# A change to a kernel

A Trainium2 kernel in raw Bass. Each change is traced through the code before it is run; then its result is given, and at the end why.

## The inputs

From the reference program:

~~~python
kernel_name = 'mk_conv_preact_d4_conv_nchw256_r4_29c0bb'
~~~

The reference program's inputs, by name, type and shape:

~~~text
x: float32 [16, 64, 16, 16]
L0_conv_od1_ca: float32 [16, 64]
L0_conv_od1_fs: float32 [64, 16]
L0_conv_od1_fc: float32 [64, 16]
L0_conv_od1_ff: float32 [64, 16]
L0_conv_od1_fw: float32 [64, 16]
L0_conv_od1_sp: float32 [1, 64, 3, 3]
L0_conv_od1_W: float32 [64, 64]
L0_conv_bn1_g: float32 [64]
L0_conv_bn1_b: float32 [64]
L0_conv_bn1_m: float32 [64]
L0_conv_bn1_v: float32 [64]
L0_conv_od2_ca: float32 [16, 64]
L0_conv_od2_fs: float32 [64, 16]
L0_conv_od2_fc: float32 [64, 16]
L0_conv_od2_ff: float32 [128, 16]
L0_conv_od2_fw: float32 [128, 16]
L0_conv_od2_sp: float32 [1, 64, 3, 3]
L0_conv_od2_W: float32 [128, 64]
L0_conv_bn2_g: float32 [128]
L0_conv_bn2_b: float32 [128]
L0_conv_bn2_m: float32 [128]
L0_conv_bn2_v: float32 [128]
L0_conv_proj_w: float32 [64, 128]
L0_conv_bn3_g: float32 [64]
L0_conv_bn3_b: float32 [64]
L0_conv_bn3_m: float32 [64]
L0_conv_bn3_v: float32 [64]
L0_conv_ca_w1: float32 [4, 64]
L0_conv_ca_w2: float32 [64, 4]
L0_conv_sa_w: float32 [1, 2, 7, 7]
L1_conv_Wk: float32 [64, 64]
L1_conv_bk: float32 [64]
L1_conv_Wq: float32 [64, 64]
L1_conv_bq: float32 [64]
L1_conv_Wv: float32 [64, 64]
L1_conv_bv: float32 [64]
L1_conv_Wr: float32 [64, 64]
L1_conv_br: float32 [64]
L1_conv_w_dw: float32 [64, 2]
L2_conv_W3: float32 [64, 64, 3, 3]
L2_conv_W1: float32 [64, 64]
L2_conv_b: float32 [64, 8]
L3_conv_w_qk: float32 [128, 64]
L3_conv_qk_g: float32 [128]
L3_conv_qk_b: float32 [128]
L3_conv_qk_m: float32 [128]
L3_conv_qk_v: float32 [128]
L3_conv_w_v: float32 [64, 64]
L3_conv_v_g: float32 [64]
L3_conv_v_b: float32 [64]
L3_conv_v_m: float32 [64]
L3_conv_v_v: float32 [64]
L3_conv_w_pe: float32 [64, 1, 5, 5]
L3_conv_pe_g: float32 [64]
L3_conv_pe_b: float32 [64]
L3_conv_pe_m: float32 [64]
L3_conv_pe_v: float32 [64]
L3_conv_w_proj: float32 [64, 64]
L3_conv_pr_g: float32 [64]
L3_conv_pr_b: float32 [64]
L3_conv_pr_m: float32 [64]
L3_conv_pr_v: float32 [64]
~~~

## The kernel

This version passes the check below. Parts that the changes do not touch are left out, as marked.

~~~python
from contextlib import ExitStack
import numpy as np
import concourse.bass as bass
from concourse import mybir
P = 128
C = 64
NB = 16
NP = NB // 2
W = 16
HW = W * W
CH = NP // 2
NG = NP // 2
GB = 2 * NG
NK = HW // P
HEADS = 8
HD = C // HEADS
AREA = 4
AP_ = HW // AREA
NT = NP * AREA
MASKED = -1e30
# ... lines 21 to 27 stand in the diff
          ("Wk", 128), ("Wq", 128), ("Wv", 128), ("Wr", 128), ("bv_row", 128), ("bq_row", 128), ("w0_row", 128),
          ("w1_row", 128),
          ("W3", 9 * 128), ("Wc", 128),
          ("qW", 128), ("kW", 128), ("vW", 128), ("pW", 128)]
BN1, BN2, BN3, BNQ, BNK, BNV, BNPE, BNPR = range(8)
PE_HALF = 8
NBN = 10
PARAM = [("g", NBN), ("b", NBN), ("m", NBN), ("v", NBN), ("bk", 1), ("br", 1), ("w0", 1), ("hb", 8), ("pe", 25), ("pe4", 10)]
def places(table):
    at, out = 0, {}
    for name, n in table:
        out[name] = (at, at + n)
# ... lines 40 to 50 stand in the diff
         + [(n, 1) for n in ("ctx", "gate", "taps", "conv", "sum", "spread")]
         + [("y2", 0), ("y3", 0), ("y2", 1), ("y3", 1), ("mlp1",), ("mlp2",), ("h4T", 0), ("h4T", 1), ("conv7",),
            ("add", 0), ("add", 1)]
         + [("norm", 1), ("in1", 0), ("in1", 1), ("pyramid",), ("levels", 0), ("levels", 1), ("levels_T", 0),
            ("levels_T", 1), ("scores1", 0), ("scores1", 1), ("mix", 0), ("mix", 1), ("out1", 0), ("out1", 1)]
         + [("norm", 2), ("het", 0), ("het", 1)])
# ... lines 57 to 76 left out
def program(nc, x_in, const_in, shift_in, weight_in, param_in, out):
# ... lines 78 to 81 left out
    X_AXIS = mybir.AxisListType.X
# ... lines 83 to 87 left out
    with ExitStack() as ctx:
        def sb(name, cols, dt=F32):
            return ctx.enter_context(nc.sbuf_tensor(name, [P, cols], dt))[:, :]
# ... lines 91 to 93 left out
        def bank(n, a=0, b=512):
            return psum[:, n * 512 + a:n * 512 + b]
        X = sb("X", NP * HW).rearrange("p (t n) -> p t n", t=NP)
# ... lines 97 to 100 left out
        def cst(name):
            return const[:, const_at[name][0]:const_at[name][1]]
# ... lines 103 to 106 left out
        ident = cst("ident")
# ... lines 108 to 111 left out
        v_pad = sb("v_pad", NP * 400).rearrange("p (t y x) -> p t y x", t=NP, y=20)
        w4 = sb("w4", 2 * 5 * 32).rearrange("p (h x o) -> p h x o", h=2, x=5)
        small_bytes = [0]
        small = sb("small", 1200)
# ... lines 116 to 119 left out
        bn_s, bn_t, bn_ve = sm(NBN), sm(NBN), sm(NBN)
# ... lines 121 to 130 left out
        mlp_s, cag = sm(NP), sm(NP)
        sT = sm(2 * NK * NB).rearrange("p (c k i) -> p c k i", c=2, k=NK)
        kmax, kbias, ksum, krec = sm(NP), sm(NP), sm(NP), sm(NP)
        lmax, lbias = ([sm(NP) for _ in range(3)] for _ in range(2))
        lsum, lrec = (sm(3 * NP).rearrange("p (t s) -> p t s", t=NP) for _ in range(2))
        pe_w, pe4_w = sm(25), sm(10)
# ... lines 137 to 143 stand in the diff
        def take(cols):
            used[0] += cols
            assert used[0] <= AREA_COLS, used[0]
            return region[:, used[0] - cols:used[0]]
# ... lines 148 to 180 left out
        e_lT = [tokens_of_pairs() for _ in range(3)]
        att = pairs(384, "p (t s c) -> p t s c", s=3)
        ctxT = pairs(128)
        mix, mix2 = e_l[0], e_l[1]
# ... lines 185 to 202 stand in the diff
            sem(n) for n in ("pairavg_loaded", "const_loaded", "param_loaded", "w_early", "w_late", "shift_loaded"))
        stored = [sem(f"stored{r}") for r in range(4)]
        v4_ready = [sem(f"v4_ready{r}") for r in range(2)]
        names = ("half_ready bn_ve_ready bn_pow_ready bias_ready bn_ready row_ready zero_ready zero3_ready diag_ready pe4_ready hetw_ready "
                 "xmean_ready y1_mm h1_ready y2_mm h2_ready y3_mm h3_ready max_ready mean_ready mlp1_mm mlp1_ready "
                 "mlp2_mm cag_ready h4_ready h4T_mm sT_part sT_ready conv7_mm map3_ready map3_mm  "
                 "k_mm  kbias_ready ek_ready ekT_mm ekT_ready xT_mm xT_ready vT_mm vT_ready qT_mm ql_ready "
# ... lines 210 to 216 stand in the diff
        (half_ready, bn_ve_ready, bn_pow_ready, bias_ready, bn_ready, row_ready, zero_ready, zero3_ready, diag_ready, pe4_ready, hetw_ready,
         xmean_ready, y1_mm, h1_ready, y2_mm, h2_ready, y3_mm, h3_ready, max_ready, mean_ready, mlp1_mm, mlp1_ready,
         mlp2_mm, cag_ready, h4_ready, h4T_mm, sT_part, sT_ready, conv7_mm, map3_ready, map3_mm,
         k_mm, kbias_ready, ek_ready, ekT_mm, ekT_ready, xT_mm, xT_ready, vT_mm, vT_ready, qT_mm, ql_ready,
# ... lines 221 to 227 stand in the diff
         map_mm, xs_ready) = ([sem(f"{n}{i + 1}") for i in range(2)] for n in (
             "ctx_mm", "ctx_ready", "gate_mm", "gate_ready", "dyn_ready", "taps_mm", "split_ready", "conv_mm",
             "conv_ready", "sum_mm", "map_ready", "map_mm", "xs_ready"))
        lbias_ready, el_ready, elT_mm, elT_ready = ([sem(f"{n}_{g}") for g in range(2)] for n in (
            "lbias_ready", "el_ready", "elT_mm", "elT_ready"))
        x_ready = [sem(f"x{l}_ready") for l in range(1, 4)]
        gn_mv, gn_avg, gn_var, gn_pow, gn_coef, xn_ready = (
            [sem(f"{n}_{g}") for g in range(2)] for n in ("gn_mv", "gn_avg", "gn_var", "gn_pow", "gn_coef", "xn_ready"))
        ring = {"bulk": [0, 1, 2, 3, 4, 5], "small": [6, 7]}
        claimed = {"bulk": 0, "small": 0}
        reader = {}
        where = {}
        def claim(pe, key, sem_of_reader, value, kind="bulk"):
            n = ring[kind][claimed[kind] % len(ring[kind])]
            claimed[kind] += 1
            if n in reader:
                pe.wait_ge(*reader[n])
            reader[n] = (sem_of_reader, value)
            where[key] = n
            return n
        block = ctx.enter_context(nc.Block())
        @block.tensor
        def _(pe):
            mm, tr = nc.tensor.matmul, nc.tensor.transpose
# ... lines 252 to 259 left out
            def context(i, g):
                _, _, ctx_src, ca, _, _ = conv_in[i]
# ... lines 262 to 269 left out
            def gates(i, g):
                _, ctx_, _, _, gates_w, n_gates = conv_in[i]
# ... lines 272 to 277 left out
            def tap_sums(i, g):
                src = conv_in[i][0]
# ... lines 280 to 288 left out
            def shift_taps(i, g):
# ... lines 290 to 294 left out
                for k in range(NK):
                    for tap in range(9):
                        dy, dx = tap // 3, tap % 3
# ... lines 298 to 316 left out
            def spread(i, g):
# ... lines 318 to 451 left out
            def context_out(t):
# ... lines 453 to 455 left out
                mm(bank(n, 0, 128), ctxT[:, t, :], wr_s, start=True, stop=True).then_inc(cw_mm, 1)
# ... lines 457 to 464 left out
            def out_product(t):
# ... lines 466 to 468 left out
                mm(bank(n, 0, HW), mix2[:, t, 0:128], q1[:, t, :], start=True, stop=True).then_inc(y1out_mm, 1)
# ... lines 470 to 486 left out
            def out1(jj, g):
                for t in (4 * g + 2 * jj, 4 * g + 2 * jj + 1):
                    out_product(t)
            def het(jj, g):
                j = 2 * g + jj
                pe.wait_ge(hetw_ready, 1)
                pe.wait_ge(xn_ready[g], 2 * NG + 2 * jj + 2)
                n = claim(pe, ("het", j), x_ready[2], 2 * j + 2)
                for tap in range(9):
                    dy, dx = tap // 3, tap % 3
# ... lines 497 to 507 stand in the diff
                mm(bank(n), wt(w), xn3[:, 2 * j:2 * j + 2, :].rearrange("p t n -> p (t n)"), start=True, stop=True)\
                    .then_inc(mm_sem, 1)
            def block3_v(t, kind):
                pe.wait_ge(v3_ready, t // 2 + 1)
                pe.wait_ge(twice_ready, 2 * (t + 1))
                n = claim(pe, ("va", t), va_ready, 2 * t + 2, kind)
                for a in range(AREA):
                    last = tr(bank(n, a * 128, (a + 1) * 128), v_twice[:, (4 * t + a) % 8, :, :].rearrange("p r m -> p (r m)"),
                              ident)
                last.then_inc(va_mm, 1)
# ... lines 518 to 524 stand in the diff
                              v4[:, j % 2, c, :, :, dx:dx + W], start=(dx == 0), stop=(dx == 4),
# ... lines 526 to 568 stand in the diff
                n = claim(pe, ("y3out", t), yout_ready, t + 1, "M")
                mm(bank(n, 0, HW), wt("pW"), opp[:, t % 2, :], start=True, stop=True).then_inc(y3out_mm, 1)
            def start3():
                for which in "kqv":
                    block3_in(0, which)
            steps = {"norm": group_means, "ctx": context, "gate": gates, "taps": tap_sums, "conv": shift_taps,
                     "sum": sum_parts, "spread": spread, "y1": y1, "y2": y2, "y3": y3, "mlp1": channel_mlp1,
                     "mlp2": channel_mlp2, "h4T": tokens4, "conv7": conv7, "add": add0, "in1": in1, "pyramid": pyramid,
                     "levels": levels1, "levels_T": levels_T, "scores1": scores1, "mix": mix1, "out1": out1, "het": het,
                     "start3": start3}
            for name, *at in SCHEDULE:
                if name in steps:
# ... lines 581 to 610 stand in the diff
            small_n = [0]
            stats_at = {}
# ... lines 613 to 620 left out
            def gn_stats(l, t, src_sem, value):
                dve.wait_ge(src_sem, value)
                v.bn_stats(stats[l][:, t, :], X[:, t, :]).then_inc(dve_small, 1)
# ... lines 624 to 629 left out
            def gn_variance(l, g):
# ... lines 631 to 637 left out
                v.scalar_tensor_tensor(out=gn_ve[l][:, c], in0=gn_d2[l][:, c], scalar=GN_EPS, in1=avg[:, :, 1],
                                       op0=ALU.add, op1=ALU.add).then_inc(gn_var[g], 1)
            def gn_coefs(l, g):
# ... lines 641 to 644 left out
                v.scalar_tensor_tensor(out=gn_nb[l][:, c], in0=avg[:, :, 0], scalar=-1.0, in1=gn_rs[l][:, c],
                                       op0=ALU.mult, op1=ALU.mult).then_inc(gn_coef[g], 1)
            def gn_apply(l, t, dst):
                dve.wait_ge(gn_coef[t // NG], l + 1)
                src = X[:, t, :]
                if len(dst.shape) == 3:
                    src = src.rearrange("p (y x) -> p y x", y=W)
                v.tensor_scalar(dst, src, gn_rs[l][:, t:t + 1], gn_nb[l][:, t:t + 1], ALU.mult, ALU.add)\
                    .then_inc(xn_ready[t // NG], 1)
            dve.wait_ge(param_loaded, 16)
            v.tensor_scalar(bn_ve, par("v"), 1e-5, None, ALU.add).then_inc(bn_ve_ready, 1)
# ... lines 656 to 705 left out
            def split_taps(i, g):
                dve.wait_ge(taps_mm[i], g + 1)
                n = where[("taps", i, g)]
                T = bank(n, 0, taps_n).rearrange("p (k i t) -> p k i t", k=NK, i=GB)
# ... lines 710 to 733 left out
                step(v.tensor_tensor(W3, W3, cst("het").unsqueeze(1).broadcast_to([P, 9, 128]), ALU.mult))
                step(v.tensor_scalar(cst("het"), cst("het"), -1.0, 1.0, ALU.mult, ALU.add))
# ... lines 736 to 822 left out
                v.tensor_tensor(ctxT[:, t, :], bank(n, 384, 512), cst("own"), ALU.mult).then_inc(ctxT_ready, 1)
# ... lines 824 to 829 left out
            def mixing(j):
# ... lines 831 to 849 left out
                for t in ts:
                    dve.wait_ge(cw_mm, t + 1)
                    dve.wait_ge(dve_small, at[t])
                    v.scalar_tensor_tensor(out=mix2[:, t, 0:128], in0=bank(where[("cw", t)], 0, 128),
                                           scalar=krec[:, t:t + 1], in1=mix[:, t, 0:128],
                                           op0=ALU.mult, op1=ALU.add).then_inc(mix_ready, 1)
            def add_out1(t):
                dve.wait_ge(y1out_mm, t + 1)
                v.scalar_tensor_tensor(out=X[:, t, :], in0=bank(where[("y1out", t)], 0, HW), scalar=w0br,
                                       in1=X[:, t, :], op0=ALU.add, op1=ALU.add).then_inc(x_ready[1], 1)
# ... lines 860 to 876 left out
            def out1(jj, g):
# ... lines 878 to 882 left out
            def het(jj, g):
                j = 2 * g + jj
                dve.wait_ge(het_mm, j + 1)
                n = where[("het", j)]
                for q in range(2):
                    t = 2 * j + q
                    v.scalar_tensor_tensor(out=X[:, t, :], in0=bank(n, q * HW, (q + 1) * HW), scalar=hb_sum,
                                           in1=X[:, t, :], op0=ALU.add, op1=ALU.add).then_inc(x_ready[2], 1)
                for t in (2 * j, 2 * j + 1):
# ... lines 892 to 959 stand in the diff
                                       in1=acc[:, t % 4, :], op0=ALU.add, op1=ALU.add).then_inc(opp_ready, 1)
            def add_out3(t):
                dve.wait_ge(y3out_mm, t + 1)
                dve.wait_ge(xt_ready, t + 1)
                if t >= 4:
                    dve.wait_ge(stored[t % 4], 16 * (t // 4))
# ... lines 966 to 1009 stand in the diff
            def gates(i, g):
                act.wait_ge(gate_mm[i], g + 1)
# ... lines 1012 to 1023 left out
            def silu1(g):
                act.wait_ge(dyn_ready[0], 3 * (g + 1))
                for t in range(NG * g, NG * (g + 1)):
                    act.wait_ge(y1_mm, t // 2 + 1)
                    q = t % 2
                    a.activation(h1[:, t, :], bank(where[("y1", t // 2)], q * HW, (q + 1) * HW), ACT.Silu,
                                 scale=sa1[:, 0, t:t + 1], bias=bn_t[:, BN1:BN1 + 1], accum_out=hsum1[:, t:t + 1])\
                        .then_inc(h1_ready, 1)
            def silu2(jj, g):
                act.wait_ge(dyn_ready[1], 3 * (g + 1))
                for t in (4 * g + 2 * jj, 4 * g + 2 * jj + 1):
                    for b in range(2):
                        act.wait_ge(y2_mm, 2 * t + b + 1)
                        a.activation(h2[:, t, b, :], bank(where[("y2", t, b)], 0, HW), ACT.Silu,
                                     scale=sa2[:, b, t:t + 1], bias=bn_t[:, BN2:BN2 + 1]).then_inc(h2_ready, 1)
            def silu3(jj, g):
                for t in (4 * g + 2 * jj, 4 * g + 2 * jj + 1):
                    act.wait_ge(y3_mm, t + 1)
                    a.activation(h3[:, t, :], bank(where[("y3", t)], 0, HW), ACT.Silu, scale=bn_s[:, BN3:BN3 + 1],
                                 bias=bn_t[:, BN3:BN3 + 1], accum_out=hsum3[:, t:t + 1]).then_inc(h3_ready, 1)
# ... lines 1044 to 1051 left out
            def exp_keys(j):
                act.wait_ge(kbias_ready, j + 1)
                for q in range(2):
                    t = 2 * j + q
                    a.activation(ek[:, t, :], bank(where[("k", j)], q * HW, (q + 1) * HW), ACT.Exp,
                                 bias=kbias[:, t:t + 1], accum_out=ksum[:, t:t + 1]).then_inc(ek_ready, 1)
            def copy_T(key, mm_sem, step, j, dst, ready):
                act.wait_ge(mm_sem, step + 1)
                a.activation(dst[:, :, 2 * j:2 * j + 2, :].rearrange("p k t c -> p t k c"),
                             bank(where[(*key, step)]).rearrange("p (t k c) -> p t k c", t=2, k=NK), ACT.Copy)\
                    .then_inc(ready, 1)
            def exp_level(j, s):
# ... lines 1064 to 1066 left out
                for q in range(2):
                    t = 2 * j + q
                    if s == 0:
                        src = xn1[:, t, :]
                    else:
                        src = bank(where[("l", j * 2 + s - 1)], q * HW, (q + 1) * HW)
                    a.activation(e_l[s][:, t, :], src, ACT.Exp, bias=lbias[s][:, t:t + 1],
                                 accum_out=lsum[:, t, s:s + 1]).then_inc(el_ready[j // 2], 1)
            def pyramid_out(g):
                for s in (1, 2):
                    for jn in range(NK):
                        step = (g * 2 + s - 1) * NK + jn
                        act.wait_ge(lT_mm, step + 1)
                        a.activation(lT[s][:, jn, 4 * g:4 * g + 4, :], bank(where[("lT", step)]).rearrange("p (t c) -> p t c", t=4),
                                     ACT.Copy).then_inc(lT_ready, 1)
# ... lines 1082 to 1089 left out
            def channel_softmax(t):
                act.wait_ge(arec_ready, t + 1)
                for s in range(3):
                    last = a.activation(att[:, t, s, :], att[:, t, s, :], ACT.Exp, scale=lrec[:, t, s:s + 1],
                                        bias=abias[:, t, s:s + 1], accum_out=asum[:, t, s:s + 1])
# ... lines 1095 to 1113 left out
            def scores1(jj, g):
                j = 2 * g + jj
                queries_out(j)
                channel_softmax(2 * j)
# ... lines 1118 to 1133 stand in the diff
                a.activation(v_pad[:, 2 * j:2 * j + 2, 2:18, 2:18],
                             bank(where[("v3", j)]).rearrange("p (t y x) -> p t y x", t=2, y=W), ACT.Identity,
                             scale=bn_s[:, BNV:BNV + 1], bias=bn_t[:, BNV:BNV + 1]).then_inc(v3_ready, 1)
            def masked_keys(j, h):
# ... lines 1138 to 1145 stand in the diff
                    act.wait_ge(e3T_mm, u - NE + 1)
                a.activation(e3[:, u % NE, :], s_sub[:, u % NE, :], ACT.Exp, scale=HD ** -0.5).then_inc(e3_ready, 1)
            def probs_out(u):
                act.wait_ge(e3T_mm, u + 1)
# ... lines 1150 to 1163 stand in the diff
                     "levels": levels1, "levels_T": levels_T, "scores1": scores1, "start3": start3}
# ... lines 1165 to 1187 stand in the diff
            g_.memset(half_neg, -0.5).then_inc(half_ready, 1)
            def gn_power(l, g):
                pool.wait_ge(gn_var[g], l + 1)
                c = slice(4 * g, 4 * g + 4)
                g_.tensor_tensor(gn_rs[l][:, c], gn_ve[l][:, c], half_neg[:, 0:4], ALU.pow).then_inc(gn_pow[g], 1)
# ... lines 1193 to 1195 left out
            g_.tensor_tensor(bn_ve, bn_ve, half_neg, ALU.pow).then_inc(bn_pow_ready, 1)
            gn_power(0, 1)
            g_.memset(xn_pad.rearrange("p t y x -> p (t y x)"), 0.0).then_inc(zero_ready, 1)
            g_.memset(v_pad.rearrange("p t y x -> p (t y x)"), 0.0).then_inc(zero3_ready, 1)
            pool.wait_ge(bn_ready, 1)
            g_.tensor_scalar(pe_w, par("pe"), bn_s[:, BNPE:BNPE + 1], None, ALU.mult).then_inc(diag_ready, 1)
            pool.wait_ge(diag_ready, 1)
            pool.wait_ge(const_loaded, 16)
            for h in range(2):
                c = slice(5 * h, 5 * h + 5)
                g_.tensor_scalar(pe4_w[:, c], par("pe4")[:, c], bn_s[:, PE_HALF + h:PE_HALF + h + 1], None, ALU.mult)\
                    .then_inc(pe4_ready, 1)
                pool.wait_ge(pe4_ready, h + 1)
                g_.tensor_tensor(w4[:, h, :, :], cst("eye4").unsqueeze(1).broadcast_to([P, 5, 32]),
                                 pe4_w[:, c].unsqueeze(2).broadcast_to([P, 5, 32]), ALU.mult).then_inc(diag_ready, 1)
            for name, *at in SCHEDULE:
# ... lines 1212 to 1230 stand in the diff
                for t in (2 * j, 2 * j + 1):
                    at = 4 * (t % 2)
                    for r in range(2):
# ... lines 1234 to 1239 stand in the diff
                sp.dma_start(X[:, 2 * j:2 * j + 2, :], x_dram[:, 2 * j:2 * j + 2, :]).then_inc(x_loaded[j], 16)
            load_x(0)
            sp.dma_start(param, param_in).then_inc(param_loaded, 16)
# ... lines 1243 to 1252 left out
            def shifted_values(j):
                sp.wait_ge(v3_ready, j + 1)
                if j >= 2:
                    sp.wait_ge(pe_mm, j - 1)
                for c in range(4):
                    for s in range(PE_ROWS):
                        sp.dma_start(v4[32 * s:32 * s + 32, j % 2, c, :, :, :],
                                     v_pad[32 * c:32 * c + 32, 2 * j:2 * j + 2, s:s + W, :]).then_inc(v4_ready[j % 2], 16)
            sp.wait_ge(x_ready[1], NP)
# ... lines 1262 to 1268 left out
            for r in range(4):
                sp.wait_ge(stored[r], 16 * NP // 4)
# ... lines 1271 to 1277 left out
    at, n = places(table)
# ... lines 1279 to 1284 left out
def constants():
    i = np.arange(P)
    same_group = (i[:, None] // 2 == i[None] // 2) * 0.5
    own = (i[:, None] // C == i[None] // C) * 1.0
    y, x = np.divmod(np.arange(HW), W)
    def blur(ksize, sigma):
# ... lines 1291 to 1295 left out
        dy, dx = y[:, None] - y[None] + r, x[:, None] - x[None] + r
# ... lines 1297 to 1300 left out
    def chunks(m):
        return m.reshape(NK, P, -1).transpose(1, 0, 2).reshape(P, -1)
    het = ((i[:, None] % C) // (C // 8) - i[None] % C) % 2 == 0
    spread = np.zeros((GB, NG, P))
    for t in range(NG):
        for b in range(2):
            spread[2 * t + b, t, b * C:(b + 1) * C] = 1.0
# ... lines 1308 to 1314 stand in the diff
    return const, chunks(pad.reshape(HW, -1) * BF16_ONE).astype(np.uint16)
def layout(i):
    def col(a):
        return np.tile(np.asarray(a).reshape(-1, 1), (P // np.asarray(a).size, 1))
    def row(a):
        return np.broadcast_to(np.tile(np.asarray(a), 2), (P, P))
# ... lines 1321 to 1351 left out
        return np.concatenate([col(a) for a in cols + [pe[:32], pe[32:]]], 1)
    pe4 = i["L3_conv_w_pe"].reshape(2, 32, 5, 5)[:, :, :PE_ROWS].transpose(2, 1, 0, 3).reshape(P, 10)
    param = pack(PARAM, {
        **{k: norms(k) for k in "gbmv"}, "bk": col(i["L1_conv_bk"]), "br": col(i["L1_conv_br"]),
        "w0": col(i["L1_conv_w_dw"][:, 0]), "hb": np.tile(i["L2_conv_b"], (2, 1)),
        "pe": np.tile(i["L3_conv_w_pe"].reshape(C, 25), (2, 1)),
# ... lines 1358 to 1374 left out
~~~

## The check

Each version is built for the chip and then run in the instruction-level simulator with its race detector on. The run must end, and the outputs must be finite and agree with the reference within bounds. A version can fail by a data race, a semaphore race, a deadlock, NaN or inf, wrong values, a read of memory that it has not written, or a refusal by the build. The simulator fills memory that was never written with NaN and refuses most reads of bytes that still belong to an earlier tile.

## Change 1, to the kernel above

~~~diff
--- before.py
+++ after.py
@@ -21,7 +21,7 @@
 BF16_ONE = 0x3F80
 GN_EPS = 1e-5
 CONST = [("pairavg", 128), ("ident", 128), ("own", 128), ("apart", 128), ("fold", 64), ("lap1", 2 * HW),
-         ("lap2", 2 * HW), ("headmask", HEADS), ("het", 128), ("spread", NG * 128), ("sumparts", GB), ("eye4", 32)]
+         ("lap2", 2 * HW), ("headmask", 4), ("het", 128), ("spread", NG * 128), ("sumparts", GB), ("eye4", 32)]
 WEIGHT = [("ca1", 32), ("gates1", 4 * 128), ("sp1", 18), ("W1", 128),
           ("ca2", 32), ("gates2", 6 * 128), ("sp2", 18), ("W2", 128), ("proj", 64), ("caw1", 8), ("caw2", 128),
           ("K7", NK * 2 * HW),
@@ -40,11 +40,10 @@
         at += n
     return out, at
 PE_ROWS = 4
-KM_ACT = 5
-KM_DVE = HEADS - KM_ACT
-STEPS_MORE = 9
-DVE_TAPS = [(dy, dx) for dy in range(PE_ROWS, 5) for dx in range(5)]
-ND = len(DVE_TAPS)
+HG = 4
+STEPS_MORE = 12
+POOL_TAPS = [(dy, dx) for dy in range(PE_ROWS, 5) for dx in range(5)]
+ND = len(POOL_TAPS)
 def level_step(jj, s):
     return jj if s == 0 else 2 + 2 * jj + s - 1
 CHAIN = ([("norm", 0)] + [(n, 0) for n in ("ctx", "gate", "taps", "conv", "sum", "spread")] + [("y1",)]
@@ -137,7 +136,7 @@
         amax, abias, asum, arec = (sm(3 * NP).rearrange("p (t s) -> p t s", t=NP) for _ in range(4))
         qmax, qsum, qrec = (sm(NP * NK * 2) for _ in range(3))
         smax = sb("smax", NT * HEADS).rearrange("p (t h) -> p t h", t=NT)
-        orec = sb("orec", NT * HEADS).rearrange("p (t h) -> p t h", t=NT)
+        orec = sb("orec", NT * HEADS).rearrange("p (t g h) -> p t g h", t=NP, g=4)
         AREA_COLS = 33300
         region = sb("region", AREA_COLS)
         used = [0]
@@ -185,18 +184,18 @@
         wr_s = sb("wr_s", 128)
         used[0] = 0
         xn3 = take(NP * HW).rearrange("p (t n) -> p t n", t=NP)
-        qb = take(NT * 128).rearrange("p (t b n) -> p t b n", t=NT, b=2)
-        k3 = take(2 * 512).rearrange("p (s n) -> p s n", s=2)
-        km = take(2 * 8 * 512).rearrange("p (s t h m) -> p s t h m", s=2, t=8, h=HEADS)
+        q3, k3 = (take(2 * 512).rearrange("p (s t m) -> p s t m", s=2, t=8) for _ in range(2))
+        km = take(2 * 4 * 512).rearrange("p (s t h m) -> p s t h m", s=2, t=8, h=HG)
         va = take(NT * 144).rearrange("p (t b h e) -> p t b h e", t=NT, b=2, h=HEADS, e=9)
         NE = 4
         s_sub = take(NE * 512).rearrange("p (r n) -> p r n", r=NE)
         e3 = take(NE * 512).rearrange("p (r n) -> p r n", r=NE)
         e3T = take(NE * 512).rearrange("p (r n) -> p r n", r=NE)
-        ob = take(8 * 128).rearrange("p (t b c) -> p t b c", t=8, b=2)
+        ob = take(2 * 256).rearrange("p (s a c) -> p s a c", s=2, a=2)
         acc, opp, yout = (xn_pad.rearrange("p t y x -> p (t y x)")[:, a * HW:b * HW].rearrange("p (s n) -> p s n", n=HW)
                           for a, b in ((0, 4), (4, 6), (6, 10)))
         v4 = take(2 * 4 * 2 * 320).rearrange("p (s c t y x) -> p s c t y x", s=2, c=4, t=2, y=16)
+        tap_v = take(2 * 512).rearrange("p (s t n) -> p s t n", s=2, t=2)
         v_twice = take(8 * 2 * AP_).rearrange("p (t r m) -> p t r m", t=8, r=2)
         x_loaded = [sem(f"x_loaded{j}") for j in range(CH)]
         pairavg_loaded, const_loaded, param_loaded, w_early, w_late, shift_loaded = (
@@ -210,7 +209,7 @@
                  " qsub_ready qexp_ready   qsm_ready q_mm q_ready "
                  "lT_mm lT_ready l_mm  a_mm amask_ready ctxT_ready "
                  "amax_ready arec_ready att_ready cw_mm mix_ready y1out_mm  "
-                 "het_mm q3_mm q3_ready k3_mm k3_ready km_act km_dve  v3_mm v3_ready twice_ready va_mm va_ready pe_mm acc_start acc_step "
+                 "het_mm q3_mm q3_ready k3_mm k3_ready km_ready v3_mm v3_ready twice_ready tap_ready va_mm va_ready pe_mm acc_start acc_step "
                  "s_mm smax_ready ssub_ready e3_ready e3T_mm e3T_ready o_mm orec_ready ob_ready oT_mm opp_ready "
                  "y3out_mm xt_ready yout_ready dve_small").split()
         S = {n: sem(n) for n in names}
@@ -221,7 +220,7 @@
          qsub_ready, qexp_ready, qsm_ready, q_mm, q_ready,
          lT_mm, lT_ready, l_mm, a_mm, amask_ready, ctxT_ready,
          amax_ready, arec_ready, att_ready, cw_mm, mix_ready, y1out_mm,
-         het_mm, q3_mm, q3_ready, k3_mm, k3_ready, km_act, km_dve, v3_mm, v3_ready, twice_ready, va_mm, va_ready, pe_mm, acc_start, acc_step,
+         het_mm, q3_mm, q3_ready, k3_mm, k3_ready, km_ready, v3_mm, v3_ready, twice_ready, tap_ready, va_mm, va_ready, pe_mm, acc_start, acc_step,
          s_mm, smax_ready, ssub_ready, e3_ready, e3T_mm, e3T_ready, o_mm, orec_ready, ob_ready, oT_mm, opp_ready,
          y3out_mm, xt_ready, yout_ready, dve_small) = (S[n] for n in names)
         (ctx_mm, ctx_ready, gate_mm, gate_ready, dyn_ready, taps_mm, split_ready, conv_mm, conv_ready, sum_mm, map_ready,
@@ -497,11 +496,11 @@
                     last = mm(bank(n), W3[:, tap, :], xn_pad[:, 2 * j:2 * j + 2, dy:dy + W, dx:dx + W],
                               start=(tap == 0), stop=(tap == 8))
                 last.then_inc(het_mm, 1)
-            ring.update(S=[0, 1, 2], T=[3], M=[4], pos=[5])
-            claimed.update(S=0, T=0, M=0, pos=0)
+            ring.update(S=[0, 1, 2, 3], T=[4], M=[5], pos=[6], o=[7])
+            claimed.update(S=0, T=0, M=0, pos=0, o=0)
             def block3_in(j, which):
                 pe.wait_ge(xn_ready[j // 2], 3 * NG + 2 * (j % 2) + 2)
-                key, w, mm_sem, ready, v = {"q": ("q3", "qW", q3_mm, q3_ready, 2 * j + 2),
+                key, w, mm_sem, ready, v = {"q": ("q3", "qW", q3_mm, q3_ready, j + 1),
                                             "k": ("k3", "kW", k3_mm, k3_ready, j + 1),
                                             "v": ("v3", "vW", v3_mm, v3_ready, j + 1)}[which]
                 n = claim(pe, (key, j), ready, v, "M")
@@ -518,7 +517,7 @@
             def block3_pos(j, dx):
                 if dx == 0:
                     pe.wait_ge(v4_ready[j % 2], 16 * 16 * (j // 2 + 1))
-                    claim(pe, ("pe", j), acc_start, 2 * j + 2, "pos")
+                    claim(pe, ("pe", j), acc_start, j + 1, "pos")
                 n = where[("pe", j)]
                 for c in range(4):
                     last = mm(bank(n)[32 * c:32 * c + 32, :], w4[:, c % 2, dx, :],
@@ -526,43 +525,52 @@
                               tile_position=(0, 32 * c))
                 if dx == 4:
                     last.then_inc(pe_mm, 1)
-            def scores3(u):
-                j = u // 8
-                if u % 8 == 0:
-                    pe.wait_ge(q3_ready, 2 * j + 2)
-                    pe.wait_ge(km_act, KM_ACT * (j + 1))
-                    pe.wait_ge(km_dve, KM_DVE * (j + 1))
-                n = claim(pe, ("s", u), ssub_ready, u + 1, "S")
-                mm(bank(n), qb[:, u, :, :].rearrange("p b n -> p (b n)"),
-                   km[:, j % 2, u % 8, :, :].rearrange("p h m -> p (h m)"), start=True, stop=True).then_inc(s_mm, 1)
-            def probs_T(u):
-                pe.wait_ge(e3_ready, u + 1)
-                n = claim(pe, ("e3T", u), e3T_ready, u + 1, "T")
-                for hp in range(HEADS // 2):
-                    last = tr(bank(n, hp * 128, (hp + 1) * 128), e3[:, u % NE, hp * 128:(hp + 1) * 128], ident)
+            def scores3(t):
+                j = t // 2
+                if t % 2 == 0:
+                    pe.wait_ge(q3_ready, j + 1)
+                    pe.wait_ge(km_ready, HG * (j + 1))
+                banks = [claim(pe, ("s", 4 * t + r), ssub_ready, 4 * t + r + 1, "S") for r in range(4)]
+                for a2 in range(2):
+                    for c in range(2):
+                        a = 4 * (t % 2) + 2 * a2 + c
+                        for r in range(4):
+                            rows = slice(32 * r, 32 * r + 32)
+                            last = mm(bank(banks[r], a2 * 256, a2 * 256 + 256)[64 * c:64 * c + 64, :],
+                                      q3[rows, j % 2, a, :], km[rows, j % 2, a, :, :].rearrange("p h m -> p (h m)"),
+                                      start=True, stop=True, tile_position=(32 * r, 64 * c))
+                            if a2 == 1 and c == 1:
+                                last.then_inc(s_mm, 1)
+            def probs_T(w):
+                pe.wait_ge(e3_ready, w + 1)
+                n = claim(pe, ("e3T", w), e3T_ready, w + 1, "T")
+                for q in range(4):
+                    last = tr(bank(n, q * 128, (q + 1) * 128), e3[:, w % NE, q * 128:(q + 1) * 128], ident)
                 last.then_inc(e3T_mm, 1)
-            def values3(u):
-                pe.wait_ge(e3T_ready, u + 1)
-                if u % 4 == 0:
-                    pe.wait_ge(va_ready, 2 * (u // 4) + 2)
-                t, a = divmod(u, AREA)
-                if a == 0:
-                    claim(pe, ("o", t), ob_ready, 2 * t + 2, "small")
-                dst = bank(where[("o", t)])[:, 0:AREA * 72].rearrange("p (a h e) -> p a h e", a=AREA, h=HEADS)
-                for hp in range(HEADS // 2):
-                    for b in range(2):
-                        half = slice(64 * b, 64 * b + 64)
-                        last = mm(dst[half, a, 2 * hp:2 * hp + 2, :].rearrange("p h e -> p (h e)"),
-                                  e3T[:, u % NE, hp * 128 + 64 * b:hp * 128 + 64 * b + 64],
-                                  va[:, u, b, 2 * hp:2 * hp + 2, :].rearrange("p h e -> p (h e)"),
-                                  start=True, stop=True)
+            def values3(w):
+                pe.wait_ge(e3T_ready, w + 1)
+                t, r = divmod(w, 4)
+                b, hh = divmod(r, 2)
+                if r == 0:
+                    pe.wait_ge(va_ready, 2 * t + 2)
+                    claim(pe, ("o", t), ob_ready, t + 1, "o")
+                dst = bank(where[("o", t)])[:, 0:AREA * 72].rearrange("p (a b h e) -> p a b h e", a=2, b=2, h=HEADS)
+                for a2 in range(2):
+                    for hp in range(2):
+                        h = 4 * hh + 2 * hp
+                        at = (2 * a2 + hp) * 128
+                        for c in range(2):
+                            half = slice(64 * c, 64 * c + 64)
+                            last = mm(dst[half, a2, b, h:h + 2, :].rearrange("p h e -> p (h e)"),
+                                      e3T[:, w % NE, at + 64 * c:at + 64 * c + 64],
+                                      va[:, 4 * t + 2 * a2 + c, b, h:h + 2, :].rearrange("p h e -> p (h e)"),
+                                      start=True, stop=True)
                 last.then_inc(o_mm, 1)
             def back3(t):
-                pe.wait_ge(ob_ready, 2 * t + 2)
-                n = claim(pe, ("oT", t), opp_ready, t + 1, "M")
-                for a in range(AREA):
-                    last = mm(bank(n, a * AP_, (a + 1) * AP_), ob[:, (4 * t + a) % 8, :, :].rearrange("p b c -> p (b c)"),
-                              cst("fold"), start=True, stop=True)
+                pe.wait_ge(ob_ready, t + 1)
+                n = claim(pe, ("oT", t), opp_ready, t + 1, "T")
+                for a2 in range(2):
+                    last = tr(bank(n, a2 * 128, a2 * 128 + 128), ob[:, t % 2, a2, :], ident)
                 last.then_inc(oT_mm, 1)
             def out3(t):
                 pe.wait_ge(opp_ready, t + 1)
@@ -581,30 +589,31 @@
                     steps[name](*at)
             scores3(0)
             pe.wait_ge(diag_ready, 3)
-            for u in range(NT + STEPS_MORE):
-                j, r = divmod(u, 8)
-                if u + 1 < NT:
-                    scores3(u + 1)
-                if 3 <= u < NT + 3:
-                    probs_T(u - 3)
-                if 4 <= u < NT + 4:
-                    values3(u - 4)
-                if j + 1 < CH and r in (0, 2, 4):
-                    block3_in(j + 1, "qkv"[r // 2])
-                if u == 0:
+            for w in range(NT + STEPS_MORE):
+                t, r = divmod(w, 4)
+                j, r8 = divmod(w, 8)
+                if r == 0 and 1 <= t < NP:
+                    scores3(t)
+                if 2 <= w < NT + 2:
+                    probs_T(w - 2)
+                if 4 <= w < NT + 4:
+                    values3(w - 4)
+                if r == 1 and 0 <= t - 2 < NP:
+                    back3(t - 2)
+                if r == 3 and 0 <= t - 2 < NP:
+                    out3(t - 2)
+                if j + 1 < CH and r8 in (0, 2, 4):
+                    block3_in(j + 1, "kqv"[r8 // 2])
+                if w == 0:
                     block3_v(0, "M")
-                if r == 6 and j + 1 < CH:
+                if r8 == 6 and j + 1 < CH:
                     block3_v(2 * (j + 1), "M")
-                if u == 1 or (r == 0 and 1 <= j < CH):
+                if w == 1 or (r8 == 0 and 1 <= j < CH):
                     block3_v(2 * j + 1, "pos")
-                if j < CH and 2 <= r < 7:
-                    block3_pos(j, r - 2)
-                if u == 1:
+                if j < CH and 2 <= r8 < 7:
+                    block3_pos(j, r8 - 2)
+                if w == 1:
                     group_means(3, 1)
-                if u >= 9 and u % 4 == 1 and (u - 9) // 4 < NP:
-                    back3((u - 9) // 4)
-                if u >= 11 and u % 4 == 3 and (u - 11) // 4 < NP:
-                    out3((u - 11) // 4)
         @block.vector
         def _(dve):
             v = nc.vector
@@ -892,68 +901,40 @@
                     gn_stats(3, t, x_ready[2], t + 1)
                 if jj:
                     gn_aggr(3, g)
-            def masked_keys(j, h):
-                dve.wait_ge(k3_ready, j + 1)
-                if j >= 2:
-                    dve.wait_ge(s_mm, 8 * (j - 1))
-                v.tensor_scalar(km[:, j % 2, :, h, :], k3[:, j % 2, :].rearrange("p (t m) -> p t m", t=8),
-                                cst("headmask")[:, h:h + 1], None, ALU.mult).then_inc(km_dve, 1)
             def values_in(t):
                 dve.wait_ge(va_mm, t + 1)
                 if t == 0:
-                    dve.wait_ge(zero3_ready, 6)
+                    dve.wait_ge(zero3_ready, 4)
                 src = bank(where[("va", t)]).rearrange("p (a g h d) -> p a g h d", a=AREA, g=8, h=2)
                 for hh in range(2):
                     half = slice(64 * hh, 64 * hh + 64)
                     dst = va[half, 4 * t:4 * t + 4, :, :, :].rearrange("p t b (g h) e -> p t (b g) h e", h=2)
                     v.tensor_copy(dst[:, :, :, hh, 0:8], src[half, :, :, hh, :]).then_inc(va_ready, 1)
-            def tap(t, i):
-                dy, dx = DVE_TAPS[i]
-                win = v_pad[:, t, dy:dy + W, dx:dx + W]
-                a = acc[:, t % 4, :].rearrange("p (y x) -> p y x", y=W)
-                if i == 0:
-                    dve.wait_ge(pe_mm, t // 2 + 1)
-                    q = t % 2
-                    prev = bank(where[("pe", t // 2)], q * HW, (q + 1) * HW).rearrange("p (y x) -> p y x", y=W)
-                    done_sem = acc_start
-                else:
-                    if i == 1:
-                        dve.wait_ge(acc_start, t + 1)
-                    else:
-                        dve.wait_ge(acc_step, (ND - 1) * 2 * (t // 2) + 2 * (i - 2) + t % 2 + 1)
-                    prev, done_sem = a, acc_step
-                v.scalar_tensor_tensor(out=a, in0=win, scalar=pe_w[:, 5 * PE_ROWS + i:5 * PE_ROWS + i + 1], in1=prev,
-                                       op0=ALU.mult, op1=ALU.add).then_inc(done_sem, 1)
-            def softmax_max(u):
-                dve.wait_ge(s_mm, u + 1)
-                src = bank(where[("s", u)]).rearrange("p (h m) -> p h m", h=HEADS)
-                v.tensor_reduce(smax[:, u, :], src, X_AXIS, ALU.max).then_inc(smax_ready, 1)
-            def softmax_in(u):
-                src = bank(where[("s", u)]).rearrange("p (h m) -> p h m", h=HEADS)
-                dve.wait_ge(smax_ready, u + 1)
-                if u >= NE:
-                    dve.wait_ge(e3_ready, u - NE + 1)
-                v.tensor_tensor(s_sub[:, u % NE, :].rearrange("p (h m) -> p h m", h=HEADS), src,
-                                smax[:, u, :].unsqueeze(2).broadcast_to([P, HEADS, AP_]), ALU.subtract)\
+            def softmax_max(w):
+                dve.wait_ge(s_mm, w + 1)
+                src = bank(where[("s", w)]).rearrange("p (h m) -> p h m", h=HEADS)
+                v.tensor_reduce(smax[:, w, :], src, X_AXIS, ALU.max).then_inc(smax_ready, 1)
+            def softmax_in(w):
+                src = bank(where[("s", w)]).rearrange("p (h m) -> p h m", h=HEADS)
+                dve.wait_ge(smax_ready, w + 1)
+                if w >= NE:
+                    dve.wait_ge(e3_ready, w - NE + 1)
+                v.tensor_tensor(s_sub[:, w % NE, :].rearrange("p (h m) -> p h m", h=HEADS), src,
+                                smax[:, w, :].unsqueeze(2).broadcast_to([P, HEADS, AP_]), ALU.subtract)\
                     .then_inc(ssub_ready, 1)
             def normalise(t):
-                dve.wait_ge(o_mm, AREA * (t + 1))
+                dve.wait_ge(o_mm, 4 * (t + 1))
                 if t >= 2:
                     dve.wait_ge(oT_mm, t - 1)
-                src = bank(where[("o", t)], 0, AREA * 72).rearrange("p (a h e) -> p a h e", a=AREA, h=HEADS)
-                own_tiles = slice(AREA * t, AREA * (t + 1))
-                v.reciprocal(orec[:, own_tiles, :], src[:, :, :, 8]).then_inc(orec_ready, 1)
+                src = bank(where[("o", t)], 0, AREA * 72).rearrange("p (g h e) -> p g h e", g=4, h=HEADS)
+                v.reciprocal(orec[:, t, :, :], src[:, :, :, 8]).then_inc(orec_ready, 1)
                 dve.wait_ge(orec_ready, t + 1)
-                at = AREA * (t % 2)
-                for b in range(2):
-                    half = slice(64 * b, 64 * b + 64)
-                    v.tensor_tensor(ob[half, at:at + AREA, b, :].rearrange("p a (h d) -> p a h d", h=HEADS),
-                                    src[half, :, :, 0:8],
-                                    orec[half, own_tiles, :].unsqueeze(3).broadcast_to([64, AREA, HEADS, HD]),
-                                    ALU.mult).then_inc(ob_ready, 1)
+                v.tensor_tensor(ob[:, t % 2, :, :].rearrange("p a (b h d) -> p (a b) h d", b=2, h=HEADS), src[:, :, :, 0:8],
+                                orec[:, t, :, :].unsqueeze(3).broadcast_to([P, 4, HEADS, HD]), ALU.mult)\
+                    .then_inc(ob_ready, 1)
             def add_pos(t):
                 dve.wait_ge(oT_mm, t + 1)
-                dve.wait_ge(acc_step, (ND - 1) * 2 * (t // 2 + 1) - 1 + t % 2)
+                dve.wait_ge(acc_step, ND * (t // 2 + 1))
                 if t >= 2:
                     dve.wait_ge(y3out_mm, t - 1)
                 v.scalar_tensor_tensor(out=opp[:, t % 2, :], in0=bank(where[("oT", t)], 0, HW), scalar=bn_t[:, BNPE:BNPE + 1],
@@ -966,44 +947,34 @@
                 v.scalar_tensor_tensor(out=yout[:, t % 4, :], in0=bank(where[("y3out", t)], 0, HW),
                                        scalar=bn_s[:, BNPR:BNPR + 1], in1=X[:, t, :], op0=ALU.mult, op1=ALU.add)\
                     .then_inc(yout_ready, 1)
-            def start3():
-                for h in range(KM_ACT, HEADS):
-                    masked_keys(0, h)
             steps = {"norm": norm, "ctx": context, "gate": gates, "taps": split_taps, "spread": map_input,
                      "later_weights": later_weights, "y3": pool_max, "mlp1": channel_mlp1, "h4T": tokens4,
                      "conv7": mean4, "add": add0, "in1": in1, "levels": levels1, "scores1": scores1, "mix": mix1,
-                     "out1": out1, "het": het, "start3": start3}
+                     "out1": out1, "het": het}
             for name, *at in SCHEDULE:
                 if name in steps:
                     steps[name](*at)
             dve.wait_ge(diag_ready, 3)
-            for u in range(NT + STEPS_MORE):
-                j, r = divmod(u, 8)
-                if u < NT:
-                    softmax_max(u)
-                for at, taps in ((7, (0,)), (8, (1,)), (9, (2, 3)), (10, (4,))):
-                    if u >= at and (u - at) % 8 == 0 and (u - at) // 8 < CH:
-                        for i in taps:
-                            for q in range(2):
-                                tap((u - at) // 8 * 2 + q, i)
-                if u < NT:
-                    softmax_in(u)
-                if u in (1, 2):
-                    values_in(u - 1)
-                if r == 7 and j + 1 < CH:
+            for w in range(NT + STEPS_MORE):
+                t, r = divmod(w, 4)
+                j, r8 = divmod(w, 8)
+                if r == 0 and 0 <= t - 2 < NP:
+                    normalise(t - 2)
+                if r == 0 and 0 <= t - 3 < NP:
+                    add_out3(t - 3)
+                if w < NT:
+                    softmax_max(w)
+                    softmax_in(w)
+                if w in (1, 2):
+                    values_in(w - 1)
+                if r8 == 7 and j + 1 < CH:
                     values_in(2 * (j + 1))
-                if r == 1 and 1 <= j < CH:
+                if r8 == 1 and 1 <= j < CH:
                     values_in(2 * j + 1)
-                if j + 1 < CH and 3 <= r < 3 + KM_DVE:
-                    masked_keys(j + 1, KM_ACT + r - 3)
-                if u == 2:
+                if w == 2:
                     norm(3, 1)
-                if u >= 8 and u % 4 == 0 and (u - 8) // 4 < NP:
-                    normalise((u - 8) // 4)
-                if u >= 10 and u % 4 == 2 and (u - 10) // 4 < NP:
-                    add_pos((u - 10) // 4)
-                if u >= 12 and u % 4 == 0 and (u - 12) // 4 < NP:
-                    add_out3((u - 12) // 4)
+                if r == 2 and 0 <= t - 2 < NP:
+                    add_pos(t - 2)
         @block.scalar
         def _(act):
             a = nc.scalar
@@ -1118,16 +1089,13 @@
                 channel_softmax(2 * j + 1)
             def block3_q(j):
                 act.wait_ge(q3_mm, j + 1)
-                if j == 0:
-                    act.wait_ge(zero3_ready, 2)
-                src = bank(where[("q3", j)]).rearrange("p (t n) -> p t n", t=8)
-                for b in range(2):
-                    half = slice(64 * b, 64 * b + 64)
-                    a.activation(qb[half, 8 * j:8 * j + 8, b, :], src[half, :, :], ACT.Identity,
-                                 scale=bn_s[half, BNQ:BNQ + 1], bias=bn_t[half, BNQ:BNQ + 1]).then_inc(q3_ready, 1)
+                if j >= 2:
+                    act.wait_ge(s_mm, 8 * (j - 1))
+                a.activation(q3[:, j % 2, :, :].rearrange("p t m -> p (t m)"), bank(where[("q3", j)]), ACT.Identity,
+                             scale=bn_s[:, BNQ:BNQ + 1], bias=bn_t[:, BNQ:BNQ + 1]).then_inc(q3_ready, 1)
             def block3_k(j):
                 act.wait_ge(k3_mm, j + 1)
-                a.activation(k3[:, j % 2, :], bank(where[("k3", j)]), ACT.Identity,
+                a.activation(k3[:, j % 2, :, :].rearrange("p t m -> p (t m)"), bank(where[("k3", j)]), ACT.Identity,
                              scale=bn_s[:, BNK:BNK + 1], bias=bn_t[:, BNK:BNK + 1]).then_inc(k3_ready, 1)
             def block3_v(j):
                 act.wait_ge(v3_mm, j + 1)
@@ -1138,8 +1106,15 @@
                 act.wait_ge(k3_ready, j + 1)
                 if j >= 2:
                     act.wait_ge(s_mm, 8 * (j - 1))
-                a.activation(km[:, j % 2, :, h, :], k3[:, j % 2, :].rearrange("p (t m) -> p t m", t=8),
-                             ACT.Copy, scale=cst("headmask")[:, h:h + 1]).then_inc(km_act, 1)
+                a.activation(km[:, j % 2, :, h, :], k3[:, j % 2, :, :],
+                             ACT.Copy, scale=cst("headmask")[:, h:h + 1]).then_inc(km_ready, 1)
+            def pos_out(j):
+                act.wait_ge(pe_mm, j + 1)
+                if j >= 2:
+                    act.wait_ge(opp_ready, 2 * j - 2)
+                at = 2 * (j % 2)
+                a.activation(acc[:, at:at + 2, :].rearrange("p s n -> p (s n)"), bank(where[("pe", j)]), ACT.Copy)\
+                    .then_inc(acc_start, 1)
             def exp3(u):
                 act.wait_ge(ssub_ready, u + 1)
                 if u >= NE:
@@ -1150,14 +1125,11 @@
                 if u >= NE:
                     act.wait_ge(o_mm, u - NE + 1)
                 a.activation(e3T[:, u % NE, :], bank(where[("e3T", u)]), ACT.Copy).then_inc(e3T_ready, 1)
-            def shifted_input(t):
-                act.wait_ge(xn_ready[t // NG], 3 * NG + t % NG + 1)
-                a.activation(X[:, t, :], X[:, t, :], ACT.Identity, bias=bn_t[:, BNPR:BNPR + 1]).then_inc(xt_ready, 1)
             def start3():
                 block3_k(0)
                 block3_q(0)
                 block3_v(0)
-                for h in range(KM_ACT):
+                for h in range(HG):
                     masked_keys(0, h)
             steps = {"gate": gates, "conv": conv_out, "sum": sum_out, "y1": silu1, "y2": silu2, "y3": silu3,
                      "mlp2": channel_gate, "conv7": spatial_gate, "in1": in1, "pyramid": pyramid_out,
@@ -1165,23 +1137,23 @@
             for name, *at in SCHEDULE:
                 if name in steps:
                     steps[name](*at)
-            for u in range(NT + 3):
-                j, r = divmod(u, 8)
-                if u >= 3:
-                    probs_out(u - 3)
-                if u < NT:
-                    exp3(u)
+            for w in range(NT + 2):
+                j, r8 = divmod(w, 8)
+                if w >= 2:
+                    probs_out(w - 2)
+                if w < NT:
+                    exp3(w)
                 if j + 1 < CH:
-                    if r == 0:
+                    if r8 == 0:
+                        block3_k(j + 1)
+                    if r8 == 2:
                         block3_q(j + 1)
-                    if r == 2:
-                        block3_k(j + 1)
-                    if r == 4:
+                    if r8 == 4:
                         block3_v(j + 1)
-                    for h in {3: (0, 1), 4: (2,), 5: (3,), 6: (4,)}.get(r, ()):
+                    for h in {1: (0,), 3: (1,), 5: (2,), 6: (3,)}.get(r8, ()):
                         masked_keys(j + 1, h)
-                if u % 4 == 1 and u // 4 < NP:
-                    shifted_input(u // 4)
+                if r8 == 7 and j < CH:
+                    pos_out(j)
         @block.gpsimd
         def _(pool):
             g_ = nc.gpsimd
@@ -1212,19 +1184,34 @@
                 if name == "norm" and at[0] in (1, 2):
                     gn_power(*at)
             pool.wait_ge(x_ready[1], NP)
-            g_.memset(qb.rearrange("p t b n -> p (t b n)"), 0.0).then_inc(zero3_ready, 1)
+            g_.memset(va.rearrange("p t b h e -> p (t b h e)"), 0.0).then_inc(zero3_ready, 1)
             gn_power(3, 0)
-            g_.memset(va.rearrange("p t b h e -> p (t b h e)"), 0.0).then_inc(zero3_ready, 1)
-            g_.memset(ob.rearrange("p t b c -> p (t b c)"), 0.0).then_inc(zero3_ready, 1)
             for hh in range(2):
-                pool.wait_ge(zero3_ready, 4 + hh)
+                pool.wait_ge(zero3_ready, 2 + hh)
                 half = slice(64 * hh, 64 * hh + 64)
                 ones = va[half, :, :, :, :].rearrange("p t b (g h) e -> p (t b g) h e", h=2)
                 g_.memset(ones[:, :, hh, 8], 1.0).then_inc(zero3_ready, 1)
-            pool.wait_ge(zero3_ready, 6)
-            for j in range(CH):
-                if j == 1:
-                    gn_power(3, 1)
+            pool.wait_ge(zero3_ready, 4)
+            def shifted_input(t):
+                pool.wait_ge(xn_ready[t // NG], 3 * NG + t % NG + 1)
+                g_.tensor_scalar(X[:, t, :], X[:, t, :], bn_t[:, BNPR:BNPR + 1], None, ALU.add).then_inc(xt_ready, 1)
+            def taps(j):
+                pool.wait_ge(acc_start, j + 1)
+                at = 2 * (j % 2)
+                a = acc[:, at:at + 2, :]
+                for i, (dy, dx) in enumerate(POOL_TAPS):
+                    n = ND * j + i
+                    if n >= 2:
+                        pool.wait_ge(acc_step, n - 1)
+                    g_.tensor_scalar(tap_v[:, n % 2, :, :].rearrange("p t (y x) -> p t y x", y=W),
+                                     v_pad[:, 2 * j:2 * j + 2, dy:dy + W, dx:dx + W],
+                                     pe_w[:, 5 * PE_ROWS + i:5 * PE_ROWS + i + 1], None, ALU.mult).then_inc(tap_ready, 1)
+                    pool.wait_ge(tap_ready, n + 1)
+                    if i:
+                        pool.wait_ge(acc_step, n)
+                    g_.tensor_tensor(a.rearrange("p s n -> p (s n)"), a.rearrange("p s n -> p (s n)"),
+                                     tap_v[:, n % 2, :, :].rearrange("p t n -> p (t n)"), ALU.add).then_inc(acc_step, 1)
+            def values_twice(j):
                 pool.wait_ge(v3_ready, j + 1)
                 if j:
                     pool.wait_ge(va_mm, 2 * j)
@@ -1234,6 +1221,14 @@
                         g_.tensor_copy(v_twice[:, at:at + 4, r, :].rearrange("p t (y x) -> p t y x", y=4),
                                        v_pad[:, t, 2:18, 2:18].rearrange("p (t y) x -> p t y x", t=4))\
                             .then_inc(twice_ready, 1)
+            values_twice(0)
+            gn_power(3, 1)
+            for t in range(NP):
+                shifted_input(t)
+            for j in range(CH):
+                if j + 1 < CH:
+                    values_twice(j + 1)
+                taps(j)
         @block.sync
         def _(sp):
             def load_x(j):
@@ -1308,7 +1303,7 @@
     const = pack(CONST, {
         "ident": np.eye(P), "pairavg": same_group, "own": own, "apart": (1.0 - own) * MASKED,
         "fold": np.concatenate([np.eye(64)] * 2), "lap1": chunks(np.eye(HW) - b1), "lap2": chunks(b1 - b2),
-        "headmask": (i[:, None] % C // HD == np.arange(HEADS)[None]) * 1.0, "het": het * own,
+        "headmask": (i[:, None] % 32 // HD == np.arange(4)[None]) * 1.0, "het": het * own,
         "spread": spread.reshape(GB, -1), "sumparts": np.concatenate([np.eye(GB)] * 3), "eye4": np.concatenate([np.eye(32)] * 4)})
     pad = np.zeros((HW, 18, 18))
     pad[np.arange(HW), y + 1, x + 1] = 1.0
~~~

### Trace

1. Inventory, in diff order.
- `CONST`: headmask narrows from 8 columns to 4.
- Constants: `HG = 4`, `STEPS_MORE = 12`, `POOL_TAPS` (5 taps, `ND` 5).
- `orec`: reshaped to (t, g, h).
- Region: `qb` goes, `q3` arrives, `km` halves, `ob` becomes 2 slots of 256, `tap_v` is new.
- Semaphores: `km_act`/`km_dve` go; `km_ready`/`tap_ready` arrive.
- Banks: S=[0..3], T=[4], M=[5], pos=[6], o=[7].
- PE: `scores3` in row tiles, new `probs_T`, `values3`, `back3` and loop.
- DVE: masked keys and taps go; `normalise` and `add_pos` change.
- ACT: `block3_q` writes `q3`, all masks run here, `pos_out` is new, `shifted_input` goes.
- Pool: fewer memsets, plus `shifted_input`, `taps`, `values_twice`.
- Host: headmask becomes modulo 32.

2. Region columns: xn3 2048, q3 and k3 2048, km 4096, va 4608, s_sub/e3/e3T 6144, ob 512, v4 5120, tap_v 1024, v_twice 1024. The sum is 26624, under 33300. Each rearrange divides: km is 2·8·4·64 = 4096, and orec is 8·4·8 = 256. Two semaphores replace two.

3. Do the row tiles of `scores3` share a bank? Tile (32r, 64c) writes `banks[r]`, so each row tile has its own bank. The Trainium skill's PSUM page warns of different row tiles in one bank × quadrant, and this layout avoids that. Operands start at partition 32r and the output at 64c, agreeing with `tile_position=(32 * r, 64 * c)`. Each matmul writes 256 columns with start and stop. A later start clears bits, not the data of the other half, and nothing accumulates. `s_mm` rises once per r on the last matmul of bank r, 4 per t, and matmuls complete in order, so `s_mm >= 4t+r+1` means that bank r is finished.

4. Layout of a score bank: partition is (c, n), column is (a2, h, m). Row block r = 2b + hh holds channels of heads 4hh..4hh+3, which is what `i % 32 // HD` selects. `probs_T` makes four blocks of (head parity, m) × (c, n). `values3` takes `at + 64 * c` and `va[:, 4t+2a2+c, b, h:h+2]`; `va` is block diagonal by head parity through `values_in` and the memset. Output (a2, b, h, e) covers 288 columns, and column 8 holds the sums. `normalise` fills a whole `ob` slot, so the removed `ob` memset is not needed. `back3` gives rows (b, ch) and columns 128·a2 + 64·c + n, which is pixel order. The values agree.

5. Slots. `q3`/`km` for j>=2 wait for `s_mm >= 8(j-1)`: for j=2 that is 8, tiles t=0 and 1, exactly the old users of slot 0. `k3` slot 0 is rewritten at ACT w=8, after its readers `masked_keys(0, h)`: `block3_k(2)` waits for `k3_mm` 3, and PE issues that product after `scores3(0)` has waited for `km_ready` 4. `ob` slot t%2 waits for `oT_mm >= t-1`. `smax` index w stays below 32.

6. Bank 4 now serves e3T and oT. Can this close a cycle? At w=9 `back3(0)` waits for `e3T_ready >= 8`, given by ACT w=9 `probs_out(7)`. At w=10 `probs_T(8)` waits for `opp_ready >= 1`, from `add_pos(0)` in DVE w=10. DVE first runs `softmax_max(10)`, needing `s_mm` 11, issued at PE w=8, and `softmax_in(10)`, needing `e3_ready` 7. `add_pos(0)` needs `acc_step` 5, hence `acc_start` 1, hence ACT w=7 `pos_out(0)`, hence `pe_mm` 1 at PE w=6. None needs PE w=10. Middle trip j=2: the same offsets give PE w=26 and ACT w=23, and `pos_out(2)` needs `opp_ready` 2, from DVE w=14. Closed.

7. Banks 0–3, 7, 5, 6. `scores3(t)` at w=4t waits for `ssub_ready` up to 4t, given by DVE w=4t-1. `values3(4t+4)` at w=4t+8 waits for `ob_ready >= t+1`, done at the top of DVE w=4t+8, whose `o_mm >= 4(t+1)` was met at PE w=4t+7. `out3(0)` at w=11 holds bank 5; the k product at w=16 or v product at w=12 waits for `yout_ready`, from `add_out3(0)` at DVE w=12. Bank 6: v transposes at w=8 wait for `acc_start` 1 (ACT w=7), and the position product at w=10 waits for `va_ready` 8 (DVE w=9). All supplied. `group_means(3, 1)` chooses its bank in lines left out; were it a "small" claim, the shared `reader` table would still cover banks 6 and 7.

8. Pool order: `values_twice(0)`, `gn_power(3, 1)`, shifts, then `values_twice(j+1)` before `taps(j)`. `block3_v(1)` at PE w=1 needs `twice_ready` 4, met before the power step, so group means and DVE w=2 `norm(3, 1)` proceed, then `xn_ready[1]`. `values_twice(1)` needs `v3_ready` 2 (ACT w=4) and `va_mm` 2 (PE w=1). For j=1, `values_twice(2)` needs ACT w=12 and `va_mm` 4 (PE w=8), needed at PE w=14. No circle.

9. Taps: `tap_v[n % 2]` is rewritten after `acc_step >= n-1`, when add n-2 has finished; each add waits for its own product and the preceding add. `add_pos` waits for `ND * (t // 2 + 1)`, all five adds of its pair. `pos_out(j)` overwrites the slot after `opp_ready >= 2j-2`, both previous users. `acc` aliases `xn_pad`, whose het matmuls precede `pe_mm` on the in-order PE. Pool operands are all SBUF.

10. Removed wait: `act.wait_ge(zero3_ready, 2)` formerly ordered the `v_pad` memset before `block3_v(0)` writes its interior, and old region readers before ACT writes. Is this now a race? ACT's write follows `v3_mm`, which follows `xn_ready[0]`, `gn_coef` and the Pool's `gn_power(3, 0)`. That instruction is behind both the `v_pad` memset and `pool.wait_ge(x_ready[1], NP)`. The GPSIMD page of the Trainium skill warns that cores are not ordered with each other, yet each core takes instructions in turn and completion needs all eight; thus the later completion includes the memset. The chain also covers `k3`, `q3` and `km` against old tenants. Inside Pool, the ones wait for 2 and 3, and DVE waits for 4, matching the new total of four increments.

11. `shifted_input` in place on X waits for each tile's layer-3 `gn_apply`; `add_out3` waits for `xt_ready >= t+1`. Ends: w reaches 43; `normalise(7)` is at 36, `back3(7)` 37, `add_pos(7)` 38, `out3(7)` 39, `add_out3(7)` 40. ACT stops at w=33 after `probs_out(31)`, and `pos_out(3)` falls at w=31.

12. No fault was found. The riskiest new access is the ACT write of `v_pad` and `q3` without the zero wait, closed by `gn_power(3, 0)` standing behind `pool.wait_ge(x_ready[1], NP)`. Next is the shared T bank, closed by step 6. What remains is whether the builder accepts a 32 × 64 fp32 tile. Alignment and bank separation fit the stated rules, so a pass is forecast.

Verdict before the run: it passes the check (chance of passing: 80 in 100).

### Result

The version passed the check.

## Why change 1 passed

A near version failed with a data race:

~~~text
RaceCondition: Serialization hazard (Pool instruction with Q7 core 0 writing SBUF partitions 64-79 then Pool instruction with Q7 core 4 writing SBUF partitions 64-79): the earlier instruction is Pool instruction #24 and engine Pool is only synchronized with Pool instructions through #23 when the current instruction issues; two Q7 cores both reading, or both writing, the same 16 SBUF partitions at the same time can corrupt data and hang the Pool engine (seen on trn2 hardware). Make the Pool engine wait for the earlier instruction's completion before it issues the current one.
Earlier instruction:
[cut]
~~~

From that version to this one:

~~~diff
--- before.py
+++ after.py
@@ -1192,4 +1192,5 @@
                 ones = va[half, :, :, :, :].rearrange("p t b (g h) e -> p (t b g) h e", h=2)
                 g_.memset(ones[:, :, hh, 8], 1.0).then_inc(zero3_ready, 1)
+            pool.wait_ge(zero3_ready, 4)
             def shifted_input(t):
                 pool.wait_ge(xn_ready[t // NG], 3 * NG + t % NG + 1)
~~~

The place where it could most easily have broken is the last "ones" memset on Pool. With `hh` = 1 its operand starts at partition 64, so its Q7 core 0 writes partitions 64-79. The next Pool compute instruction is the first `g_.tensor_copy` of `values_twice(0)`, whose operands cover all 128 partitions from 0, so its core 4 writes those same partitions. Program order does not order different cores; the message says this can corrupt data and hang the engine, seen on trn2.

`pool.wait_ge(zero3_ready, 4)` keeps it right. The increments are the `v_pad` memset 1, the `va` memset 2 and the two ones memsets 3 and 4, so 4 means that the last memset has completed.

The near version lacks only that line. Its Pool last waited for `zero3_ready` 3, before the `hh` = 1 memset; the wait for `v3_ready` does not cover that memset. This fits "only synchronized with Pool instructions through #23", with #24 likely the `hh` = 1 memset and the later one likely that `tensor_copy`. The message names cores and partitions, and its listing of the instructions is cut. DVE waits for 4 itself in `values_in`, so the line serves Pool's own cores. The change lowers this wait from 6 to 4, matching the two memsets removed. The rule comes from the message; the GPSIMD page warns likewise that consecutive Pool instructions are no barrier.

The trace in hindsight. The counts of steps 2 to 11 hold on recount but for one in step 7: the region is 26624 columns, `zero3_ready` totals four, and the last `add_out3` is at w=40. Step 7 is wrong in one clause: only the v product at w=12 waits for `add_out3(0)`. The k product at w=16 follows `out3(1)` at w=15 in bank 5, so it waits for `yout_ready` 2 from `add_out3(1)` at DVE w=16, which is supplied too, so the forecast stands. Step 10 came nearest to the near version's fault: it counted the memsets' waits and cited the warning about cores, but did not mention `pool.wait_ge(zero3_ready, 4)` or the partition-64 start of the `hh` = 1 memset. Step 12 therefore ranked other accesses as riskiest. Step 7 left the bank of `group_means(3, 1)` to lines left out. The result settles step 12's doubt about the builder taking the 32 × 64 fp32 tile, and shows no collision or deadlock in the simulator; nothing about a chip run.

To carry over. When Pool memsets are removed or their waits renumbered, check each Pool instruction that starts at a partition other than 0 against the full-height Pool instructions before and after it, and find between them a wait or an explicit drain that covers the earlier one's completion.
